# A change to a kernel

A Trainium2 kernel in raw Bass. Each change is traced through the code before it is run; then its result is given, and at the end why.

## The inputs

From the reference program:

~~~python
kernel_name = 'mk_adaln_d1_jaxref_r8_0d29f3'
_drawn_inputs = setup_inputs
def setup_inputs(seed: int=0):
    np.random.seed(seed)
    _w = jnp.asarray
    def _L0_attn_setup():
        import jax, jax.numpy as jnp
        import numpy as np
        EPS = 1.1920929e-07
        def _rms(x):
            return x * jax.lax.rsqrt(jnp.mean(x * x, axis=-1, keepdims=True) + EPS)
        key = jax.random.key(seed)
        k0, k1, k2, k3 = jax.random.split(key, 4)
        B, S, D, DFF = (4, 256, 256, 1024)
        x = jax.random.normal(k0, (B, S, D), dtype=jnp.float32)
        w_qkv = jax.random.normal(k1, (3 * D, D), dtype=jnp.float32) * 0.02
        w_swiglu = jax.random.normal(k2, (2 * DFF, D), dtype=jnp.float32) * 0.02
        w_out = jax.random.normal(k3, (D, DFF), dtype=jnp.float32) * 0.02
        return {'x': x, 'w_qkv': w_qkv, 'w_swiglu': w_swiglu, 'w_out': w_out}
    _L0_attn_in = _L0_attn_setup()
    def _L0_ffn_setup():
        import jax, jax.numpy as jnp
        import numpy as np
        DIM_IN = 256
        DIM_HIDDEN = 1024
        key = jax.random.key(seed)
        k_x, k_g, k_u, k_d = jax.random.split(key, 4)
        s_in = 1.0 / np.sqrt(DIM_IN)
        s_hid = 1.0 / np.sqrt(DIM_HIDDEN)
        x = jax.random.normal(k_x, (4, 256, DIM_IN), dtype=jnp.float32)
        w_gate = jax.random.uniform(k_g, (DIM_HIDDEN, DIM_IN), jnp.float32, -s_in, s_in)
        w_up = jax.random.uniform(k_u, (DIM_HIDDEN, DIM_IN), jnp.float32, -s_in, s_in)
        w_down = jax.random.uniform(k_d, (DIM_IN, DIM_HIDDEN), jnp.float32, -s_hid, s_hid)
        return {'x': x, 'w_gate': w_gate, 'w_up': w_up, 'w_down': w_down}
    _L0_ffn_in = _L0_ffn_setup()
    _L0_c = _w((lambda *s: np.random.randn(*s).astype(np.float32) * 0.05)(1, 256))
    _L0_wmod = _w((lambda *s: np.random.randn(*s).astype(np.float32) * 0.05)(256, 6 * 256) * 256 ** (-0.5))
    _d = {'L0_attn_x': _L0_attn_in['x'], 'L0_attn_w_qkv': _L0_attn_in['w_qkv'], 'L0_attn_w_swiglu': _L0_attn_in['w_swiglu'], 'L0_attn_w_out': _L0_attn_in['w_out'], 'L0_ffn_w_gate': _L0_ffn_in['w_gate'], 'L0_ffn_w_up': _L0_ffn_in['w_up'], 'L0_ffn_w_down': _L0_ffn_in['w_down'], 'L0_c': _L0_c, 'L0_wmod': _L0_wmod}
    _x0 = _d['L0_attn_x']
    _d['L0_attn_x'] = jax.random.normal(jax.random.fold_in(jax.random.key(seed), 1), (1, 2048, 256), dtype=_x0.dtype)
    del _x0
    return _d
def setup_inputs(seed=0):
    import zlib
    import numpy as np
    out = dict(_drawn_inputs(seed))
    spreads = {}
    factors = {'L0_attn_w_qkv': 8.0,
     'L0_attn_w_swiglu': 8.0,
     'L0_attn_w_out': 8.0,
     'L0_ffn_w_gate': 8.0,
     'L0_ffn_w_up': 8.0,
     'L0_ffn_w_down': 8.0}
    for name, (base, spread) in spreads.items():
        noise = np.random.default_rng([zlib.crc32(name.encode()), seed]).standard_normal(out[name].shape)
        drawn = base * np.exp(spread * noise) if base else spread * noise
        out[name] = jnp.asarray(drawn.astype(out[name].dtype))
    for name, factor in factors.items():
        out[name] = (out[name] * factor).astype(out[name].dtype)
    return out
~~~

## The kernel

This version passes the check below. Parts that the changes do not touch are left out, as marked.

~~~python
import concourse.bass as bass
from concourse import mybir
from contextlib import ExitStack
P = 128
S, D, F = 2048, 256, 1024
CH = 512
NC = S // CH
TT = CH // P
KD = D // P
J = F // P
LN_EPS = 1e-05
RMS_EPS = 1.1920929e-07
CUM_EPS = 1e-06
GATE_MIN = 0.25
MIX, FFN = 0, 1
# ... lines 16 to 24 left out
SCAN_IN = {0: 1, 2: 2, 4: 3}
# ... lines 26 to 38 left out
def turn(what, which):
    return TRANSIT.index((what, which))
def adaln_kernel(nc, x_d, c_d, wmod_d, wqkv_d, wmix_up_d, wmix_out_d, wffn_up_d, wffn_down_d, out_d):
# ... lines 42 to 44 left out
    with ctx:
        at = [(nc.sbuf_base + 63) // 64 * 64]
        names = {}
        def place(name, shape, dt, offset=None):
            size = 4
            for n in shape[1:]:
                size *= n
            if offset is None:
                offset = at[0]
                at[0] += (size + 31) // 32 * 32
                assert at[0] <= nc.sbuf_usable_end, (name, at[0])
            names[name] = offset
            return nc.alloc_sbuf_tensor_at(name, shape, dt, offset=offset)
# ... lines 58 to 61 left out
        wqkv_hi, wqkv_lo, wqkv_raw = split_pair("wqkv", [P, 3, KD, D])
        up_hi, up_lo, up_raw, down_hi, down_lo, down_raw = ([None, None] for _ in range(6))
# ... lines 64 to 66 left out
        tok = place("tok", [P, NC, TT, D], f32)
        h_tok = place("h_tok", [P, TT, D], f32)
        hs_tok = place("hs_tok", [P, TT, D], f32)
# ... lines 70 to 75 left out
        q_fm, k_fm, v_fm = (place(n, [P, KD, CH], f32) for n in ("q_fm", "k_fm", "v_fm"))
        sq_q = place("sq_q", [P, KD, CH], f32, offset=names["hs_tok"])
        sq_k = place("sq_k", [P, KD, CH], f32, offset=names["h_tok"])
        sq_k0 = place("sq_k0", [P, KD, CH], f32, offset=names["x2_tok"])
        ss_hi, ss_lo = (place(n, [P, 2, CH], f32r) for n in ("ss_hi", "ss_lo"))
# ... lines 81 to 83 left out
        wmod = place("wmod", [P, KD, 6 * D], f32, offset=names["hid_hi"])
        assert names["hid_lo"] == names["hid_hi"] + HS_SLOTS * CH * 4 and KD * 6 * D == 2 * HS_SLOTS * CH
        mod_scale, mod_shift, gate_tok = (place(n, [P, D], f32) for n in ("mod_scale", "mod_shift", "gate_tok"))
        ident = place("ident", [P, P], f32)
        ones_r = place("ones_r", [P, P], f32r)
        ones = place("ones", [P, P], f32, offset=names["x2_hi"])
        silu_c = place("silu_c", [P, KD], f32)
        silu_c_wide = place("silu_c_wide", [P, KD, P], f32, offset=names["x2_lo"])
# ... lines 92 to 95 left out
        stats = place("stats", [P, TT, 6], f32)
        mean_var = place("mean_var", [P, TT, 2], f32)
        rstd = place("rstd", [P, TT], f32)
        stats2 = place("stats2", [P, TT, 6], f32)
        mean_var2 = place("mean_var2", [P, TT, 2], f32)
        rstd2 = place("rstd2", [P, TT], f32)
        h_sum = place("h_sum", [P, TT], f32)
        h_rms = place("h_rms", [P, TT], f32)
# ... lines 104 to 109 stand in the diff
        gate_ps = [pb(f"gate_ps{n}") for n in range(2)]
        up_ps = [pb(f"up_ps{n}") for n in range(2)]
        out_ps = [pb(f"out_ps{n}") for n in range(KD)]
        tr_ps = [pb(f"tr_ps{n}") for n in range(2)]
        r_q = sq_q[:, 0, :]
        def k_squares(c):
            return sq_k0 if c == 0 else sq_k
# ... lines 117 to 123 stand in the diff
        silu_c_ok, wide_ok = sem("silu_c_ok"), sem("wide_ok")
        mod_ps_ok, mod_ok, col_sb_ok, cols_ok = (sem(n) for n in ("mod_ps_ok", "mod_ok", "col_sb_ok", "cols_ok"))
        sum_full, sum_free = sem("sum_full"), sem("sum_free")
        dve_step, pool_step, act_step = sem("dve_step"), sem("pool_step"), sem("act_step")
        wqkv_hi_ok, wqkv_lo_ok = sem("wqkv_hi_ok"), sem("wqkv_lo_ok")
        w_hi_ok = [sem(f"w_hi_ok{layer}") for layer in (MIX, FFN)]
# ... lines 130 to 141 stand in the diff
            sem(n) for n in ("gate_full", "up_full", "silu_ok", "hid_ok", "hid_hi_ok", "hid_lo_ok", "down_done"))
# ... lines 143 to 154 stand in the diff
                link(engine.tensor_scalar(ss_hi[:, n, :], sq[:, 0, :], 1.0, 0.0, ALU.mult, ALU.add))
                engine.tensor_tensor(ss_lo[:, n, :], sq[:, 0, :], ss_hi[:, n, :].bitcast(f32), ALU.subtract).then_inc(ss_ok, 1)
        def split_lo(engine, wait_ge, layer, j):
            wait_ge(w_hi_ok[layer], 2 * j + 2)
            for hi, lo, raw in ((up_hi, up_lo, up_raw), (down_hi, down_lo, down_raw)):
                engine.tensor_tensor(lo[layer][:, j], raw[layer][:, j], hi[layer][:, j].bitcast(f32), ALU.subtract).then_inc(w_lo_ok[layer][j], 1)
        def y_low(engine, wait_ge, c):
            if c >= 1:
                wait_ge(up_full, J * (BLOCKS.index((MIX, c - 1)) + 1))
            for f in range(KD):
                wait_ge(y_hi_ok, KD * c + f + 1)
                engine.tensor_tensor(y_lo[:, f, :], v_fm[:, f, :], y_hi[:, f, :].bitcast(f32), ALU.subtract).then_inc(y_lo_ok, 1)
        block = ctx.enter_context(nc.Block())
        @block.sync
# ... lines 169 to 183 stand in the diff
            for c in range(2, NC):
                sp.dma_start(tok[:, c], tok_v[:, c]).then_inc(tok_in[c], 16)
            out_v = out_d.rearrange("a (c t p) d -> p (a c) t d", p=P, t=TT)
            for c in range(NC):
                for f in range(2):
                    sp.wait_ge(tr_free[f], turn("back", BLOCKS.index((FFN, c))) + 1)
                    sp.dma_start(out_v[:, c, 2 * f:2 * f + 2], tok[:, c, 2 * f:2 * f + 2]).then_inc(stored, 16)
# ... lines 191 to 209 stand in the diff
                            col = m * D + f * P
                            last = nc.tensor.matmul(up_ps[0][:, m * KD + f:m * KD + f + 1], wmod[:, k, col:col + P],
                                                    silu_c[:, k:k + 1], start=k == 0, stop=k == KD - 1)
                last.then_inc(mod_ps_ok, 1)
            def transit_transpose(what, which, src):
                n = turn(what, which)
                for f in range(KD):
                    if n >= 1:
                        pe.wait_ge(tr_free[f], n)
                    for t in range(TT):
# ... lines 220 to 226 stand in the diff
                transit_transpose("x", c, x2_tok)
            def transit_back(b):
                n = turn("back", b)
                pe.wait_ge(out_taken, KD * (b + 1))
                for g in range(2):
                    pe.wait_ge(tr_free[g], n)
                    for u in range(2):
                        for f in range(KD):
                            col = (u * KD + f) * P
# ... lines 236 to 242 stand in the diff
                    for f in range(KD):
# ... lines 244 to 250 stand in the diff
                        nc.tensor.matmul(tr_ps[f][:, :], wqkv_hi[:, part, k, cols_f], h_hi[:, k, :], start=k == 0, stop=False)
# ... lines 252 to 265 stand in the diff
            def hidden_tile(t):
                b, j = divmod(t, J)
                layer, c = BLOCKS[b]
                src_hi, src_lo = (y_hi, y_lo) if layer == MIX else (x2_hi, x2_lo)
                if j == 0:
                    pe.wait_ge(y_lo_ok if layer == MIX else x2_lo_ok, KD * (c + 1))
# ... lines 272 to 274 left out
                for which, bank, taken, full in ((1, gate_ps[t % 2], silu_ok, gate_full), (0, up_ps[t % 2], hid_ok, up_full)):
                    if t >= 2:
                        pe.wait_ge(taken, t - 1)
                    for k in range(KD):
                        nc.tensor.matmul(bank[:, :], hi[:, j, k, which, :], src_hi[:, k, :], start=k == 0, stop=False)
                        nc.tensor.matmul(bank[:, :], hi[:, j, k, which, :], src_lo[:, k, :], start=False, stop=False)
                        last = nc.tensor.matmul(bank[:, :], lo[:, j, k, which, :], src_hi[:, k, :], start=False, stop=k == KD - 1)
                    last.then_inc(full, 1)
            def down_tile(t):
# ... lines 284 to 292 left out
                for f in range(KD):
                    cols_f = slice(f * P, (f + 1) * P)
                    nc.tensor.matmul(out_ps[f][:, :], hi[:, j, cols_f], hid_hi[:, s, :], start=j == 0, stop=False)
# ... lines 296 to 312 stand in the diff
                b, j = divmod(t, J)
                hidden_tile(t)
                if t >= LAG:
# ... lines 316 to 344 left out
                else:
                    if j == 2:
                        transit_back(b - 1)
                    if j == 6 and BLOCKS[b - 1][0] == MIX:
                        transit_x(BLOCKS[b - 1][1])
            for t in range(NB * J - LAG, NB * J):
                down_tile(t)
# ... lines 352 to 363 stand in the diff
                    act.wait_ge(y_ok, KD * c)
# ... lines 365 to 403 stand in the diff
                    act.wait_ge(den_ok, KD * c + f + 1)
                    nc.scalar.activation(k_fm[:, f, :], q_fm[:, f, :], ACT.Ln).then_inc(ln_ok, 1)
                    act.wait_ge(ln_ok, KD * c + f + 1)
                    nc.scalar.activation(k_fm[:, f, :], k_fm[:, f, :], ACT.Exp, scale=-1.0).then_inc(guess_ok, 1)
            def y_high(c):
                if c >= 1:
                    act.wait_ge(up_full, J * (BLOCKS.index((MIX, c - 1)) + 1))
                for f in range(KD):
# ... lines 412 to 423 stand in the diff
                layer, c = BLOCKS[b]
                if b >= 1:
                    act.wait_ge(tr_full[1], turn("back", b - 1) + 1)
# ... lines 427 to 430 left out
                act.wait_ge(down_done, J * (b + 1))
# ... lines 432 to 434 left out
            def take_x(c):
                n = turn("x", c)
                for f in range(KD):
                    act.wait_ge(tr_full[f], n + 1)
                    nc.scalar.activation(x2_fm[:, f, :], tr_ps[f][:, :], ACT.Identity, scale=cols[:, 4, f:f + 1],
                                         bias=cols[:, 3, f:f + 1]).then_inc(tr_free[f], 1)
# ... lines 441 to 445 left out
            def split_hi(layer, j):
                nc.scalar.activation(up_hi[layer][:, j], up_raw[layer][:, j], ACT.Copy).then_inc(w_hi_ok[layer], 1)
                nc.scalar.activation(down_hi[layer][:, j], down_raw[layer][:, j], ACT.Copy).then_inc(w_hi_ok[layer], 1)
            def silu_tile(t):
# ... lines 450 to 452 left out
                nc.scalar.activation(hid[:, t % 2, :], gate_ps[t % 2][:, :], ACT.Silu).then_inc(silu_ok, 1)
            def hi_tile(t):
                act.wait_ge(hid_ok, t + 1)
                if t >= HS_SLOTS:
                    act.wait_ge(down_done, t - HS_SLOTS + 1)
                nc.scalar.activation(hid_hi[:, t % HS_SLOTS, :], hid[:, t % 2, :], ACT.Copy).then_inc(hid_hi_ok, 1)
            act.wait_ge(c_in, 16)
# ... lines 460 to 485 stand in the diff
                b, j = divmod(t, J)
                if t < NB * J:
                    silu_tile(t)
# ... lines 489 to 492 left out
                if b == 0:
                    if j == 0:
                        take_h(1)
                    if j == 1:
                        take_squares("k", 1)
                        take_squares("q", 1)
                    if j == 2:
                        take_v(1)
# ... lines 501 to 507 stand in the diff
                        exp_q(SCAN_IN[b])
                    if j == SCAN_AT[b] + 3:
                        nc.scalar.preload_act_table_set(LN_EXP)
# ... lines 511 to 540 left out
        def _(dve):
            steps = [0]
            def link(ins):
# ... lines 544 to 549 stand in the diff
                link(last)
                for t in range(TT):
                    last = nc.vector.bn_aggr(mv[:, t, :], st[:, t, :])
                last.then_inc(done, 1)
            def normalise(dst, src, mv, rs, rs_ok, n, done):
                dve.wait_ge(rs_ok, n)
                for t in range(TT):
                    last = nc.vector.tensor_scalar(dst[:, t, :], src[:, t, :], mv[:, t, 0:1], rs[:, t:t + 1], ALU.subtract, ALU.mult)
                last.then_inc(done, 1)
            def ln1_stats(c):
                dve.wait_ge(tok_in[c], 16)
                token_stats(tok[:, c], stats, mean_var, stats_ok)
# ... lines 562 to 598 stand in the diff
                if layer == MIX:
                    dve.wait_ge(resid_ok, c + 1)
                for g in range(2):
                    dve.wait_ge(tr_full[g], n + 1)
                    rows = tok[:, c, 2 * g:2 * g + 2, :].rearrange("p t d -> p (t d)")
                    nc.vector.tensor_tensor(rows, tr_ps[g][:, :], rows, ALU.add).then_inc(tr_free[g], 1)
# ... lines 605 to 614 left out
            def take_x(c):
                for f in range(KD):
                    dve.wait_ge(x2_hi_ok, KD * c + f + 1)
                    nc.vector.tensor_tensor(x2_lo[:, f, :], x2_fm[:, f, :], x2_hi[:, f, :].bitcast(f32), ALU.subtract).then_inc(x2_lo_ok, 1)
            def mul_tile(t):
                dve.wait_ge(silu_ok, t + 1)
                dve.wait_ge(up_full, t + 1)
                nc.vector.tensor_tensor(hid[:, t % 2, :], up_ps[t % 2][:, :], hid[:, t % 2, :], ALU.mult).then_inc(hid_ok, 1)
            def lo_tile(t):
                dve.wait_ge(hid_hi_ok, t + 1)
                s = t % HS_SLOTS
# ... lines 626 to 631 stand in the diff
            link(nc.vector.memset(ones[:, :], 1.0))
            nc.vector.memset(minus_half[:, :], -0.5).then_inc(consts, 1)
# ... lines 634 to 658 stand in the diff
                link(nc.vector.tensor_scalar(dst, src, GATE_MIN, None, ALU.max))
                link(nc.vector.scalar_tensor_tensor(out=dst, in0=src, scalar=-1.0, in1=dst, op0=ALU.mult, op1=ALU.max))
# ... lines 661 to 675 stand in the diff
            link(gate_of(cols[:, 2, :], col_m[:, 2, :], col_t[:, 0, :]))
            link(gate_of(cols[:, 5, :], col_m[:, 5, :], col_t[:, 1, :]))
            nc.vector.tensor_copy(cols[:, 3, :], col_m[:, 3, :])
            nc.vector.tensor_scalar(cols[:, 4, :], col_m[:, 4, :], 1.0, None, ALU.add).then_inc(cols_ok, 1)
            for t in range(NB * J + 1):
# ... lines 681 to 687 left out
                if b in SCAN_IN:
                    c = SCAN_IN[b]
                    if b == 0 and j == 0:
                        take_h(c)
# ... lines 692 to 704 stand in the diff
                    if j < 4:
                        split_lo(nc.vector, dve.wait_ge, MIX, j + 4)
# ... lines 707 to 723 left out
        def _(pool):
            steps = [0]
            def link(ins):
                steps[0] += 1
                ins.then_inc(pool_step, 1)
                pool.wait_ge(pool_step, steps[0])
# ... lines 730 to 732 left out
            def token_rstd(c):
                pool.wait_ge(stats_ok, c + 1)
                power_of(rstd[:, :], mean_var[:, :, 1], 1.0, LN_EPS, rstd_ok)
            def token_rstd2(c):
                pool.wait_ge(stats2_ok, c + 1)
                power_of(rstd2[:, :], mean_var2[:, :, 1], 1.0, LN_EPS, rstd2_ok)
            def token_rms(c):
# ... lines 740 to 746 stand in the diff
                nc.gpsimd.tensor_tensor(h_tok[:, :, :], h_tok[:, :, :], wide, ALU.add).then_inc(h_ok, 1)
            def scale_by_rms(c):
                pool.wait_ge(h_rms_ok, c + 1)
                for t in range(TT):
                    last = nc.gpsimd.tensor_scalar(hs_tok[:, t, :], h_tok[:, t, :], h_rms[:, t:t + 1], 0.0, ALU.mult, ALU.add)
# ... lines 752 to 780 stand in the diff
                if b in PROJECT_IN:
                    c = PROJECT_IN[b]
                    token_rstd(c)
# ... lines 784 to 792 left out
                    sums_of_squares(nc.gpsimd, pool.wait_ge, link, c)
                    if b == 1:
# ... lines 795 to 801 stand in the diff
def kernel(L0_attn_x, L0_attn_w_qkv, L0_attn_w_swiglu, L0_attn_w_out, L0_ffn_w_gate, L0_ffn_w_up, L0_ffn_w_down, L0_c, L0_wmod):
    import numpy as np
# ... lines 804 to 819 left out
    ins = [nc.dram_tensor(n, a.shape, f32, kind="ExternalInput").ap() for n, a in arrays.items()]
# ... lines 821 to 823 left out
~~~

## The check

Each version is built for the chip and then run in the instruction-level simulator with its race detector on. The run must end, and the outputs must be finite and agree with the reference within bounds. A version can fail by a data race, a semaphore race, a deadlock, NaN or inf, wrong values, a read of memory that it has not written, or a refusal by the build. The simulator fills memory that was never written with NaN and refuses most reads of bytes that still belong to an earlier tile. The race detector takes semaphore waits and drains, with what follows from them, as order. Queue order serves between TensorE's matmuls and transposes, except in the row-tile case below; on another engine it does not order a compute instruction's write after an earlier compute instruction's read, whatever the distance. It also counts as data races, when nothing orders them, two engines on one PSUM bank and 32-partition quadrant, reads included; two matmuls from different row tiles of one tiling mode into one bank and quadrant; and two Pool instructions in which different Q7 cores both read or both write the same 16 partitions, the cores being counted from each operand's start partition. A wait on an engine's compute instruction covers its earlier compute instructions. Most reads of SBUF or PSUM bytes last written under another tensor's name are refused, padding included.

## Change 1, to the kernel above

~~~diff
--- before.py
+++ after.py
@@ -104,6 +104,7 @@
         minus_half = place("minus_half", [P, TT], f32)
         one_col = place("one_col", [P, 1], f32)
         eps_col = place("eps_col", [P, 1], f32)
+        ln_eps_col = place("ln_eps_col", [P, 1], f32)
         carry = place("carry", [P, 2, KD], f32)
         def pb(name):
             return ctx.enter_context(nc.psum_tensor(name, [P, CH], f32))
@@ -117,7 +118,8 @@
         def sem(name):
             return ctx.enter_context(nc.semaphore(name))
         c_in, wqkv_in = sem("c_in"), sem("wqkv_in")
-        wmod_in = [sem(f"wmod_in{n}") for n in range(2)]
+        wmod_in = [sem(f"wmod_in{n}") for n in range(4)]
+        tok_first_in = [sem(f"tok_first_in{n}") for n in range(2)]
         tok_in = [sem(f"tok_in{n}") for n in range(NC)]
         up_in, down_in = ([sem(f"{n}_in{layer}") for layer in (MIX, FFN)] for n in ("up", "down"))
         consts, ident_ok, ones_ok = sem("consts"), sem("ident_ok"), sem("ones_ok")
@@ -130,12 +132,15 @@
         w_lo_ok = [[sem(f"w_lo_ok{layer}_{j}") for j in range(J)] for layer in (MIX, FFN)]
         stats_ok, rstd_ok, norm_ok = sem("stats_ok"), sem("rstd_ok"), sem("norm_ok")
         h_ok, h_sum_ok, h_rms_ok, hs_ok = sem("h_ok"), sem("h_sum_ok"), sem("h_rms_ok"), sem("hs_ok")
+        gated_ok = sem("gated_ok")
         resid_ok = sem("resid_ok")
         tr_full = [sem(f"tr_full{n}") for n in range(2)]
         tr_free = [sem(f"tr_free{n}") for n in range(2)]
         h_hi_ok, h_lo_ok = sem("h_hi_ok"), sem("h_lo_ok")
         sq_ok, ss_ok, qkv_ok = sem("sq_ok"), sem("ss_ok"), sem("qkv_ok")
-        rk_ok, rq_ok, kn_ok, qn_ok, w_ok, e_ok = (sem(n) for n in ("rk_ok", "rq_ok", "kn_ok", "qn_ok", "w_ok", "e_ok"))
+        rk_ok, rq_ok, w_ok, e_ok, q_sum_ok = (sem(n) for n in ("rk_ok", "rq_ok", "w_ok", "e_ok", "q_sum_ok"))
+        kn_ok, qn_ok = ([sem(f"{n}{f}") for f in range(KD)] for n in ("kn_ok", "qn_ok"))
+        ng_ok = sem("ng_ok")
         den_ok, ln_ok, guess_ok = sem("den_ok"), sem("ln_ok"), sem("guess_ok")
         y_ok, y_hi_ok, y_lo_ok = (sem(n) for n in ("y_ok", "y_hi_ok", "y_lo_ok"))
         gate_full, up_full, silu_ok, hid_ok, hid_hi_ok, hid_lo_ok, down_done = (
@@ -143,12 +148,16 @@
         out_taken, x2_ok, stats2_ok, rstd2_ok = sem("out_taken"), sem("x2_ok"), sem("stats2_ok"), sem("rstd2_ok")
         x2_fm_ok, x2_hi_ok, x2_lo_ok = sem("x2_fm_ok"), sem("x2_hi_ok"), sem("x2_lo_ok")
         final_ok, stored = sem("final_ok"), sem("stored")
+        def h_ok_at(c, t=TT - 1):
+            return TT * c + t + 1 if c < 2 else TT * 2 + c - 1
+        def norm(engine, wait_ge, what, c, f):
+            wait_ge(rk_ok if what == "k" else rq_ok, c + 1)
+            dst, r, done = (k_fm, k_squares(c)[:, 0, :], kn_ok) if what == "k" else (q_fm, r_q, qn_ok)
+            engine.tensor_tensor(dst[:, f, :], dst[:, f, :], r, ALU.mult).then_inc(done[f], 1)
         def sums_of_squares(engine, wait_ge, link, c):
             for n, (what, sq) in enumerate((("k", k_squares(c)), ("q", sq_q))):
                 for f in range(KD):
                     wait_ge(tr_free[f], turn(what, c) + 1)
-                if c == 1:
-                    wait_ge(sum_full, n + 1)
                 if c >= 2:
                     wait_ge(tr_full[n], turn("s", c - 1) + 1)
                 link(engine.tensor_tensor(sq[:, 0, :], sq[:, 0, :], sq[:, 1, :], ALU.add))
@@ -169,15 +178,19 @@
         def _(sp):
             sp.dma_start(c_sb[:, :], c_d).then_inc(c_in, 16)
             tok_v = x_d.rearrange("a (c t p) d -> p (a c) t d", p=P, t=TT)
-            sp.dma_start(tok[:, 0], tok_v[:, 0]).then_inc(tok_in[0], 16)
-            sp.dma_start(wmod[:, :, 0:2 * D], wmod_d[:, :, 0:2 * D]).then_inc(wmod_in[0], 16)
+            sp.dma_start(wmod[:, :, D:2 * D], wmod_d[:, :, D:2 * D]).then_inc(wmod_in[0], 16)
+            for t in range(0, TT, 2):
+                sp.dma_start(tok[:, 0, t:t + 2], tok_v[:, 0, t:t + 2]).then_inc(tok_first_in[t // 2], 16)
+            sp.dma_start(wmod[:, :, 0:D], wmod_d[:, :, 0:D]).then_inc(wmod_in[1], 16)
             sp.dma_start(wqkv_raw[:, :, :, :], wqkv_d).then_inc(wqkv_in, 16)
-            sp.dma_start(wmod[:, :, 2 * D:6 * D], wmod_d[:, :, 2 * D:6 * D]).then_inc(wmod_in[1], 16)
+            sp.dma_start(wmod[:, :, 2 * D:3 * D], wmod_d[:, :, 2 * D:3 * D]).then_inc(wmod_in[2], 16)
             sp.dma_start(tok[:, 1], tok_v[:, 1]).then_inc(tok_in[1], 16)
+            for js in (slice(0, 2), slice(2, J)):
+                sp.dma_start(up_raw[MIX][:, js], wmix_up_d[:, js]).then_inc(up_in[MIX], 16)
+                sp.dma_start(down_raw[MIX][:, js], wmix_out_d[:, js]).then_inc(down_in[MIX], 16)
+                if js.start == 0:
+                    sp.dma_start(wmod[:, :, 3 * D:6 * D], wmod_d[:, :, 3 * D:6 * D]).then_inc(wmod_in[3], 16)
             half = J // 2
-            for n in range(2):
-                sp.dma_start(up_raw[MIX][:, n * half:(n + 1) * half], wmix_up_d[:, n * half:(n + 1) * half]).then_inc(up_in[MIX], 16)
-            sp.dma_start(down_raw[MIX][:, :, :], wmix_out_d).then_inc(down_in[MIX], 16)
             for n in range(2):
                 sp.dma_start(up_raw[FFN][:, n * half:(n + 1) * half], wffn_up_d[:, n * half:(n + 1) * half]).then_inc(up_in[FFN], 16)
             sp.dma_start(down_raw[FFN][:, :, :], wffn_down_d).then_inc(down_in[FFN], 16)
@@ -191,19 +204,14 @@
             sp.wait_ge(stored, 16 * 2 * NC)
         @block.tensor
         def _(pe):
-            def modulation():
-                pe.wait_ge(wide_ok, KD)
-                pe.wait_ge(wmod_in[0], 16)
-                for m in (1, 0):
-                    for k in range(KD):
-                        last = nc.tensor.matmul(gate_ps[m][:, 0:D], silu_c_wide[:, k, :], wmod[:, k, m * D:(m + 1) * D], start=k == 0, stop=k == KD - 1)
-                    last.then_inc(mod_ps_ok, 1)
-            def modulation_gate():
-                pe.wait_ge(wmod_in[1], 16)
+            def modulation(m, part, bank):
+                pe.wait_ge(wmod_in[part], 16)
                 for k in range(KD):
-                    last = nc.tensor.matmul(up_ps[1][:, 0:D], silu_c_wide[:, k, :], wmod[:, k, 2 * D:3 * D], start=k == 0, stop=k == KD - 1)
+                    last = nc.tensor.matmul(bank[:, 0:D], silu_c_wide[:, k, :], wmod[:, k, m * D:(m + 1) * D], start=k == 0, stop=k == KD - 1)
                 last.then_inc(mod_ps_ok, 1)
             def modulation_columns():
+                pe.wait_ge(wmod_in[2], 16)
+                pe.wait_ge(wmod_in[3], 16)
                 for m in range(2, 6):
                     for f in range(KD):
                         for k in range(KD):
@@ -220,7 +228,7 @@
                         last = nc.tensor.transpose(tr_ps[f][:, t * P:(t + 1) * P], src[:, t, f * P:(f + 1) * P], ident[:, :])
                     last.then_inc(tr_full[f], 1)
             def transit_h(c):
-                pe.wait_ge(hs_ok, c + 1)
+                pe.wait_ge(hs_ok, c + 2)
                 transit_transpose("h", c, hs_tok)
             def transit_x(c):
                 pe.wait_ge(x2_ok, c + 1)
@@ -236,7 +244,7 @@
                             tt = 2 * g + u
                             last = nc.tensor.transpose(tr_ps[g][:, col:col + P], out_fm[:, f, tt * P:(tt + 1) * P], ident[:, :])
                     last.then_inc(tr_full[g], 1)
-            def project(what, c):
+            def project(what, c, tiles=range(KD)):
                 part = PARTS.index(what)
                 n = turn(what, c)
                 if what == "k":
@@ -244,7 +252,7 @@
                         pe.wait_ge(tr_free[f], turn("h", c) + 1)
                 if c == 0:
                     pe.wait_ge(wqkv_lo_ok, part + 1)
-                for f in range(KD):
+                for f in tiles:
                     pe.wait_ge(tr_free[f], n)
                     cols_f = slice(f * P, (f + 1) * P)
                     for k in range(KD):
@@ -252,14 +260,18 @@
                         nc.tensor.matmul(tr_ps[f][:, :], wqkv_hi[:, part, k, cols_f], h_lo[:, k, :], start=False, stop=False)
                         last = nc.tensor.matmul(tr_ps[f][:, :], wqkv_lo[:, part, k, cols_f], h_hi[:, k, :], start=False, stop=k == KD - 1)
                     last.then_inc(tr_full[f], 1)
-            def sum_first(f):
-                pe.wait_ge(ss_ok, f + 1)
-                nc.tensor.matmul(out_ps[f][:, :], ones_r[:, :], ss_hi[:, f, :], start=True, stop=False)
-                nc.tensor.matmul(out_ps[f][:, :], ones_r[:, :], ss_lo[:, f, :], start=False, stop=True).then_inc(sum_full, 1)
+            def sum_first_k():
+                for f in range(KD):
+                    pe.wait_ge(tr_free[f], turn("k", 0) + 1)
+                    last = nc.tensor.matmul(out_ps[0][:, :], ones[:, :], sq_k0[:, f, :], start=f == 0, stop=f == KD - 1)
+                last.then_inc(sum_full, 1)
+            def sum_first_q():
+                pe.wait_ge(q_sum_ok, 1)
+                nc.tensor.matmul(out_ps[1][:, :], ones[:, :], sq_q[:, 0, :], start=True, stop=True).then_inc(sum_full, 1)
             def sums(c):
                 n = turn("s", c)
                 for f in range(2):
-                    pe.wait_ge(ss_ok, 2 * c + f + 1)
+                    pe.wait_ge(ss_ok, 2 * (c - 1) + f + 1)
                     pe.wait_ge(tr_free[f], n)
                     nc.tensor.matmul(tr_ps[f][:, :], ones_r[:, :], ss_hi[:, f, :], start=True, stop=False)
                     nc.tensor.matmul(tr_ps[f][:, :], ones_r[:, :], ss_lo[:, f, :], start=False, stop=True).then_inc(tr_full[f], 1)
@@ -296,17 +308,21 @@
                     nc.tensor.matmul(out_ps[f][:, :], hi[:, j, cols_f], hid_lo[:, s, :], start=False, stop=False)
                     last = nc.tensor.matmul(out_ps[f][:, :], lo[:, j, cols_f], hid_hi[:, s, :], start=False, stop=j == J - 1)
                 last.then_inc(down_done, 1)
-            modulation()
+            pe.wait_ge(wide_ok, KD)
+            modulation(1, 0, gate_ps[1])
+            modulation(0, 1, gate_ps[0])
+            modulation(2, 2, up_ps[1])
             pe.wait_ge(ident_ok, 1)
             transit_h(0)
-            modulation_gate()
             project("k", 0)
-            project("q", 0)
+            project("q", 0, [0])
+            sum_first_k()
+            project("q", 0, [1])
+            project("v", 0, [0])
+            sum_first_q()
+            project("v", 0, [1])
+            modulation_columns()
             pe.wait_ge(ones_ok, 1)
-            sum_first(0)
-            project("v", 0)
-            sum_first(1)
-            modulation_columns()
             pe.wait_ge(mod_ok, 1)
             pe.wait_ge(col_sb_ok, 1)
             for t in range(NB * J):
@@ -352,12 +368,13 @@
             transit_back(NB - 1)
         @block.scalar
         def _(act):
+            act_steps = [0]
             def take_h(c):
                 n = turn("h", c)
                 for f in range(KD):
                     act.wait_ge(tr_full[f], n + 1)
                     nc.scalar.activation(h_hi[:, f, :], tr_ps[f][:, :], ACT.Copy).then_inc(h_hi_ok, 1)
-            def take_squares(what, c):
+            def take_squares(what, c, tiles=range(KD)):
                 dst, sq = (q_fm, sq_q) if what == "q" else (k_fm, k_squares(c))
                 n = turn(what, c)
                 if c >= 1 and what == "q":
@@ -365,39 +382,47 @@
                 if c >= 1 and what == "k":
                     act.wait_ge(y_ok, KD * c)
                     act.wait_ge(resid_ok, c + 1)
-                for f in range(KD):
+                for f in tiles:
                     act.wait_ge(tr_full[f], n + 1)
                     nc.scalar.activation(dst[:, f, :], tr_ps[f][:, :], ACT.Copy).then_inc(qkv_ok, 1)
                     nc.scalar.activation(sq[:, f, :], tr_ps[f][:, :], ACT.Square).then_inc(tr_free[f], 1)
-            def take_v(c):
+            def take_v(c, tiles=range(KD)):
                 n = turn("v", c)
                 if c >= 1:
                     act.wait_ge(y_lo_ok, KD * c)
-                for f in range(KD):
+                for f in tiles:
                     act.wait_ge(tr_full[f], n + 1)
                     nc.scalar.activation(v_fm[:, f, :], tr_ps[f][:, :], ACT.Copy).then_inc(tr_free[f], 1)
-            def rms_factors(c):
-                r_k = k_squares(c)[:, 0, :]
-                for f, r, done in ((0, r_k, rk_ok), (1, r_q, rq_ok)):
-                    if c == 0:
-                        act.wait_ge(sum_full, f + 1)
-                        nc.scalar.activation(r, out_ps[f][:, :], ACT.Ln, scale=1.0 / D, bias=eps_col[:, :]).then_inc(sum_free, 1)
-                        act.wait_ge(sum_free, f + 1)
-                    else:
-                        n = turn("s", c)
-                        act.wait_ge(tr_full[f], n + 1)
-                        nc.scalar.activation(r, tr_ps[f][:, :], ACT.Ln, scale=1.0 / D, bias=eps_col[:, :]).then_inc(tr_free[f], 1)
-                        act.wait_ge(tr_free[f], n + 1)
-                    nc.scalar.activation(r, r, ACT.Exp, scale=-0.5).then_inc(done, 1)
-                    if c == 0 and f == 0:
-                        take_v(0)
+            def rms_factor(c, f):
+                r, done = ((k_squares(c)[:, 0, :], rk_ok), (r_q, rq_ok))[f]
+                if c == 0:
+                    act.wait_ge(sum_full, f + 1)
+                    nc.scalar.activation(r, out_ps[f][:, :], ACT.Ln, scale=1.0 / D, bias=eps_col[:, :]).then_inc(sum_free, 1)
+                    act.wait_ge(sum_free, f + 1)
+                else:
+                    n = turn("s", c)
+                    act.wait_ge(tr_full[f], n + 1)
+                    nc.scalar.activation(r, tr_ps[f][:, :], ACT.Ln, scale=1.0 / D, bias=eps_col[:, :]).then_inc(tr_free[f], 1)
+                    act.wait_ge(tr_free[f], n + 1)
+                nc.scalar.activation(r, r, ACT.Exp, scale=-0.5).then_inc(done, 1)
+            def token_power(dst, src, by, plus, done):
+                nc.scalar.activation(dst, src, ACT.Ln, scale=by, bias=plus).then_inc(act_step, 1)
+                act_steps[0] += 1
+                act.wait_ge(act_step, act_steps[0])
+                nc.scalar.activation(dst, dst, ACT.Exp, scale=-0.5).then_inc(done, 1)
+            def token_rstd(c):
+                act.wait_ge(stats_ok, c + 1)
+                token_power(rstd[:, :], mean_var[:, :, 1], 1.0, ln_eps_col[:, :], rstd_ok)
+            def token_rms(c):
+                act.wait_ge(h_sum_ok, c + 1)
+                token_power(h_rms[:, :], h_sum[:, :], 1.0 / D, eps_col[:, :], h_rms_ok)
             def exp_k(c):
                 for f in range(KD):
-                    act.wait_ge(kn_ok, KD * c + f + 1)
+                    act.wait_ge(kn_ok[f], c + 1)
                     nc.scalar.activation(k_fm[:, f, :], k_fm[:, f, :], ACT.Exp).then_inc(w_ok, 1)
             def exp_q(c):
                 for f in range(KD):
-                    act.wait_ge(qn_ok, KD * c + f + 1)
+                    act.wait_ge(qn_ok[f], c + 1)
                     nc.scalar.activation(q_fm[:, f, :], q_fm[:, f, :], ACT.Exp, scale=-1.0).then_inc(e_ok, 1)
             def recip_guess(c):
                 for f in range(KD):
@@ -412,12 +437,11 @@
                     act.wait_ge(y_ok, KD * c + f + 1)
                     nc.scalar.activation(y_hi[:, f, :], v_fm[:, f, :], ACT.Copy).then_inc(y_hi_ok, 1)
             def h_squares(c):
-                act.wait_ge(h_ok, 1 if c == 0 else c + 2)
                 if c >= 1:
-                    act.wait_ge(qn_ok, KD * c)
+                    for f in range(KD):
+                        act.wait_ge(qn_ok[f], c)
                 for t in range(TT):
-                    if c == 0 and t == TT // 2:
-                        act.wait_ge(h_ok, 2)
+                    act.wait_ge(h_ok, h_ok_at(c, t))
                     last = nc.scalar.activation(hs_tok[:, t, :], h_tok[:, t, :], ACT.Square, accum_out=h_sum[:, t:t + 1])
                 last.then_inc(h_sum_ok, 1)
             def take_out(b):
@@ -460,26 +484,38 @@
             nc.scalar.activation(silu_c[:, :], c_sb[:, :], ACT.Silu).then_inc(silu_c_ok, 1)
             nc.scalar.preload_act_table_set(LN_EXP)
             act.wait_ge(consts, 1)
+            token_rstd(0)
             h_squares(0)
+            token_rms(0)
+            act.wait_ge(h_rms_ok, 1)
+            for t in range(TT // 2, TT):
+                last = nc.scalar.activation(hs_tok[:, t, :], h_tok[:, t, :], ACT.Copy, scale=h_rms[:, t:t + 1])
+            last.then_inc(hs_ok, 1)
             act.wait_ge(wqkv_in, 16)
             for part in range(3):
                 nc.scalar.activation(wqkv_hi[:, part], wqkv_raw[:, part], ACT.Copy).then_inc(wqkv_hi_ok, 1)
             take_h(0)
+            token_rstd(1)
             take_squares("k", 0)
-            take_squares("q", 0)
-            rms_factors(0)
+            take_squares("q", 0, [0])
+            rms_factor(0, 0)
+            take_squares("q", 0, [1])
+            take_v(0, [0])
             exp_k(0)
+            rms_factor(0, 1)
+            take_v(0, [1])
             exp_q(0)
+            act.wait_ge(up_in[MIX], 32)
+            act.wait_ge(down_in[MIX], 32)
+            for j in range(J // 2):
+                split_hi(MIX, j)
             act.wait_ge(mod_ps_ok, 4)
             nc.scalar.activation(col_sb[:, 2 * KD:], up_ps[0][:, 2 * KD:6 * KD], ACT.Copy).then_inc(col_sb_ok, 1)
-            act.wait_ge(up_in[MIX], 32)
-            act.wait_ge(down_in[MIX], 16)
-            for j in range(J // 2):
-                split_hi(MIX, j)
             recip_guess(0)
+            h_squares(1)
+            token_rms(1)
             nc.scalar.preload_act_table_set(SILU)
             y_high(0)
-            h_squares(1)
             for j in range(J // 2, J):
                 split_hi(MIX, j)
             for t in range(NB * J + 1):
@@ -501,7 +537,8 @@
                 if b in SCAN_IN:
                     if j == SCAN_AT[b]:
                         nc.scalar.preload_act_table_set(LN_EXP)
-                        rms_factors(SCAN_IN[b])
+                        rms_factor(SCAN_IN[b], 0)
+                        rms_factor(SCAN_IN[b], 1)
                     if j == SCAN_AT[b] + 1:
                         nc.scalar.preload_act_table_set(LN_EXP)
                         exp_k(SCAN_IN[b])
@@ -544,6 +581,23 @@
                 steps[0] += 1
                 ins.then_inc(dve_step, 1)
                 dve.wait_ge(dve_step, steps[0])
+            def later(ins):
+                steps[0] += 1
+                ins.then_inc(dve_step, 1)
+            def settle():
+                dve.wait_ge(dve_step, steps[0])
+            def modulated_norm(c):
+                for t in range(TT):
+                    later(nc.vector.scalar_tensor_tensor(out=h_tok[:, t, :], in0=tok[:, c, t, :], scalar=mean_var[:, t, 0:1],
+                                                         in1=mod_scale[:, :], op0=ALU.subtract, op1=ALU.mult))
+                if c == 0:
+                    dve.wait_ge(mod_ps_ok, 2)
+                    later(nc.vector.tensor_copy(mod_shift[:, :], gate_ps[0][:, 0:D]))
+                settle()
+                dve.wait_ge(rstd_ok, c + 1)
+                for t in range(TT):
+                    nc.vector.scalar_tensor_tensor(out=h_tok[:, t, :], in0=h_tok[:, t, :], scalar=rstd[:, t:t + 1],
+                                                   in1=mod_shift[:, :], op0=ALU.mult, op1=ALU.add).then_inc(h_ok, 1)
             def token_stats(src, st, mv, done):
                 for t in range(TT):
                     last = nc.vector.bn_stats(st[:, t, :], src[:, t, :])
@@ -562,37 +616,36 @@
             def ln1_normalise(c):
                 dve.wait_ge(resid_ok, c)
                 if c >= 2:
-                    dve.wait_ge(kn_ok, KD * c)
+                    for f in range(KD):
+                        dve.wait_ge(kn_ok[f], c)
                 normalise(h_tok, tok[:, c], mean_var, rstd, rstd_ok, c + 1, norm_ok)
             def take_h(c):
                 for f in range(KD):
                     dve.wait_ge(h_hi_ok, KD * c + f + 1)
                     nc.vector.tensor_tensor(h_lo[:, f, :], tr_ps[f][:, :], h_hi[:, f, :].bitcast(f32), ALU.subtract).then_inc(tr_free[f], 1)
-            def k_norm(c):
-                dve.wait_ge(rk_ok, c + 1)
-                r_k = k_squares(c)[:, 0, :]
-                for f in range(KD):
-                    nc.vector.tensor_tensor(k_fm[:, f, :], k_fm[:, f, :], r_k, ALU.mult).then_inc(kn_ok, 1)
             def scan(c, f):
                 dve.wait_ge(w_ok, KD * c + f + 1)
-                link(nc.vector.tensor_tensor(v_fm[:, f, :], v_fm[:, f, :], k_fm[:, f, :], ALU.mult))
+                dve.wait_ge(tr_free[f], turn("v", c) + 1)
+                link(nc.vector.scalar_tensor_tensor(out=v_fm[:, f, :], in0=v_fm[:, f, :], scalar=-1.0, in1=k_fm[:, f, :],
+                                                    op0=ALU.mult, op1=ALU.mult))
                 link(nc.vector.tensor_tensor_scan(k_fm[:, f, :], one_col[:, :].to_broadcast([P, CH]), k_fm[:, f, :],
                                                   carry[:, 0, f:f + 1], ALU.mult, ALU.add))
                 link(nc.vector.tensor_tensor_scan(v_fm[:, f, :], one_col[:, :].to_broadcast([P, CH]), v_fm[:, f, :],
                                                   carry[:, 1, f:f + 1], ALU.mult, ALU.add))
-                nc.vector.tensor_copy(carry[:, 0, f:f + 1], k_fm[:, f, CH - 1:CH])
-                link(nc.vector.tensor_copy(carry[:, 1, f:f + 1], v_fm[:, f, CH - 1:CH]))
+                later(nc.vector.tensor_copy(carry[:, 0, f:f + 1], k_fm[:, f, CH - 1:CH]))
+                later(nc.vector.tensor_copy(carry[:, 1, f:f + 1], v_fm[:, f, CH - 1:CH]))
             def denominator(c, f):
                 dve.wait_ge(e_ok, KD * c + f + 1)
                 nc.vector.scalar_tensor_tensor(out=q_fm[:, f, :], in0=q_fm[:, f, :], scalar=1.0, in1=k_fm[:, f, :],
                                                op0=ALU.add, op1=ALU.mult).then_inc(den_ok, 1)
-            def reciprocal(c, f):
+            def newton_factor(c, f):
                 dve.wait_ge(guess_ok, KD * c + f + 1)
-                link(nc.vector.tensor_tensor(q_fm[:, f, :], q_fm[:, f, :], k_fm[:, f, :], ALU.mult))
-                link(nc.vector.scalar_tensor_tensor(out=q_fm[:, f, :], in0=q_fm[:, f, :], scalar=-2.0, in1=k_fm[:, f, :],
-                                                    op0=ALU.add, op1=ALU.mult))
-                nc.vector.scalar_tensor_tensor(out=v_fm[:, f, :], in0=v_fm[:, f, :], scalar=-1.0, in1=q_fm[:, f, :],
-                                               op0=ALU.mult, op1=ALU.mult).then_inc(y_ok, 1)
+                later(nc.vector.tensor_tensor(q_fm[:, f, :], q_fm[:, f, :], k_fm[:, f, :], ALU.mult))
+            def quotient(c, f):
+                dve.wait_ge(ng_ok, KD * c + f + 1)
+                settle()
+                nc.vector.scalar_tensor_tensor(out=v_fm[:, f, :], in0=q_fm[:, f, :], scalar=-2.0, in1=v_fm[:, f, :],
+                                               op0=ALU.add, op1=ALU.mult).then_inc(y_ok, 1)
             def take_back(b):
                 layer, c = BLOCKS[b]
                 n = turn("back", b)
@@ -626,6 +679,7 @@
                 nc.vector.tensor_tensor(hid_lo[:, s, :], hid[:, t % 2, :], hid_hi[:, s, :].bitcast(f32), ALU.subtract).then_inc(hid_lo_ok, 1)
             nc.vector.memset(one_col[:, :], 1.0)
             nc.vector.memset(eps_col[:, :], RMS_EPS)
+            nc.vector.memset(ln_eps_col[:, :], LN_EPS)
             nc.vector.memset(carry[:, 0, :], CUM_EPS)
             nc.vector.memset(carry[:, 1, :], 0.0)
             nc.vector.memset(ones_r[:, :].bitcast(f32), 1.0).then_inc(ones_ok, 1)
@@ -634,25 +688,23 @@
             dve.wait_ge(silu_c_ok, 1)
             for k in range(KD):
                 nc.vector.tensor_scalar(silu_c_wide[:, k, :], ones[:, :], silu_c[:, k:k + 1], None, ALU.mult).then_inc(wide_ok, 1)
-            dve.wait_ge(tok_in[0], 16)
-            token_stats(tok[:, 0], stats, mean_var, stats_ok)
-            normalise(h_tok, tok[:, 0], mean_var, rstd, rstd_ok, 1, norm_ok)
+            for t in range(TT):
+                if t % 2 == 0:
+                    dve.wait_ge(tok_first_in[t // 2], 16)
+                later(nc.vector.bn_stats(stats[:, t, :], tok[:, 0, t, :]))
+            settle()
+            for t in range(TT):
+                last = nc.vector.bn_aggr(mean_var[:, t, :], stats[:, t, :])
+            last.then_inc(stats_ok, 1)
             dve.wait_ge(mod_ps_ok, 1)
-            link(nc.vector.tensor_scalar(mod_scale[:, :], gate_ps[1][:, 0:D], 1.0, None, ALU.add))
-            for g in range(2):
-                half_h = h_tok[:, g * TT // 2:(g + 1) * TT // 2, :]
-                link(nc.vector.tensor_tensor(half_h, half_h, mod_scale[:, :].unsqueeze(1).to_broadcast([P, TT // 2, D]), ALU.mult))
-                if g == 0:
-                    dve.wait_ge(mod_ps_ok, 2)
-                    link(nc.vector.tensor_copy(mod_shift[:, :], gate_ps[0][:, 0:D]))
-                nc.vector.tensor_tensor(half_h, half_h, mod_shift[:, :].unsqueeze(1).to_broadcast([P, TT // 2, D]), ALU.add).then_inc(h_ok, 1)
+            later(nc.vector.tensor_scalar(mod_scale[:, :], gate_ps[1][:, 0:D], 1.0, None, ALU.add))
+            settle()
+            dve.wait_ge(stats_ok, 1)
+            modulated_norm(0)
             dve.wait_ge(h_rms_ok, 1)
-            for t in range(TT):
+            for t in range(TT // 2):
                 last = nc.vector.tensor_scalar(hs_tok[:, t, :], h_tok[:, t, :], h_rms[:, t:t + 1], None, ALU.mult)
             last.then_inc(hs_ok, 1)
-            for part in range(3):
-                dve.wait_ge(wqkv_hi_ok, part + 1)
-                nc.vector.tensor_tensor(wqkv_lo[:, part], wqkv_raw[:, part], wqkv_hi[:, part].bitcast(f32), ALU.subtract).then_inc(wqkv_lo_ok, 1)
             take_h(0)
             def gate_of(dst, src, tmp):
                 link(nc.vector.tensor_scalar(tmp, src, 0.0, 2.0, ALU.is_ge, ALU.mult))
@@ -661,15 +713,26 @@
                 return nc.vector.scalar_tensor_tensor(out=dst, in0=tmp, scalar=-1.0, in1=dst, op0=ALU.add, op1=ALU.mult)
             dve.wait_ge(mod_ps_ok, 3)
             gate_of(gate_tok[:, :], up_ps[1][:, 0:D], out_fm[:, 0, 0:D]).then_inc(mod_ok, 1)
+            dve.wait_ge(hs_ok, 2)
+            dve.wait_ge(mod_ok, 1)
+            nc.vector.tensor_tensor(h_tok[:, :, :], h_tok[:, :, :], gate_tok[:, :].unsqueeze(1).to_broadcast([P, TT, D]),
+                                    ALU.mult).then_inc(gated_ok, 1)
             ln1_stats(1)
-            sums_of_squares(nc.vector, dve.wait_ge, link, 0)
-            ln1_normalise(1)
-            k_norm(0)
+            dve.wait_ge(resid_ok, 1)
+            dve.wait_ge(stats_ok, 2)
+            modulated_norm(1)
             for f in range(KD):
-                scan(0, f)
-                denominator(0, f)
+                dve.wait_ge(tr_free[f], turn("q", 0) + 1)
+            nc.vector.tensor_tensor(sq_q[:, 0, :], sq_q[:, 0, :], sq_q[:, 1, :], ALU.add).then_inc(q_sum_ok, 1)
+            norm(nc.vector, dve.wait_ge, "k", 0, 0)
+            scan(0, 0)
+            norm(nc.vector, dve.wait_ge, "q", 0, 1)
+            scan(0, 1)
+            denominator(0, 0)
+            denominator(0, 1)
             for f in range(KD):
-                reciprocal(0, f)
+                newton_factor(0, f)
+                quotient(0, f)
             y_low(nc.vector, dve.wait_ge, 0)
             dve.wait_ge(col_sb_ok, 1)
             col_m = col_sb[:, :].rearrange("p (m f) -> p m f", f=KD)
@@ -692,13 +755,15 @@
                     if b == 0 and j == 1:
                         sums_of_squares(nc.vector, dve.wait_ge, link, c)
                     if j == SCAN_AT[b]:
-                        k_norm(c)
+                        norm(nc.vector, dve.wait_ge, "k", c, 0)
+                        norm(nc.vector, dve.wait_ge, "q", c, 1)
                     for f in range(KD):
                         if j == SCAN_AT[b] + 1 + f:
                             scan(c, f)
                             denominator(c, f)
                         if j == SCAN_AT[b] + 3:
-                            reciprocal(c, f)
+                            newton_factor(c, f)
+                            quotient(c, f)
                 if j == J - 1 and b + 1 in PROJECT_IN:
                     ln1_stats(PROJECT_IN[b + 1])
                 if b == 0:
@@ -740,7 +805,7 @@
                 pool.wait_ge(h_sum_ok, c + 1)
                 power_of(h_rms[:, :], h_sum[:, :], 1.0 / D, RMS_EPS, h_rms_ok)
             def modulate(c):
-                pool.wait_ge(norm_ok, c + 1)
+                pool.wait_ge(norm_ok, c - 1)
                 wide = mod_scale[:, :].unsqueeze(1).to_broadcast([P, TT, D])
                 link(nc.gpsimd.tensor_tensor(h_tok[:, :, :], h_tok[:, :, :], wide, ALU.mult))
                 wide = mod_shift[:, :].unsqueeze(1).to_broadcast([P, TT, D])
@@ -752,29 +817,30 @@
                 last.then_inc(hs_ok, 1)
             def residual(c):
                 pool.wait_ge(mod_ok, 1)
-                pool.wait_ge(hs_ok, c + 1)
+                pool.wait_ge(hs_ok, c + 2)
                 wide = gate_tok[:, :].unsqueeze(1).to_broadcast([P, TT, D])
                 link(nc.gpsimd.tensor_tensor(h_tok[:, :, :], h_tok[:, :, :], wide, ALU.mult))
                 nc.gpsimd.tensor_tensor(tok[:, c], tok[:, c], h_tok[:, :, :], ALU.add).then_inc(resid_ok, 1)
-            def q_norm(c):
-                pool.wait_ge(rq_ok, c + 1)
-                for f in range(KD):
-                    nc.gpsimd.tensor_tensor(q_fm[:, f, :], q_fm[:, f, :], r_q, ALU.mult).then_inc(qn_ok, 1)
+            def guess_times_num(c):
+                for f in range(KD):
+                    pool.wait_ge(guess_ok, KD * c + f + 1)
+                    nc.gpsimd.tensor_tensor(v_fm[:, f, :], v_fm[:, f, :], k_fm[:, f, :], ALU.mult).then_inc(ng_ok, 1)
             link(nc.gpsimd.memset(ident[:, :], 0.0))
             nc.gpsimd.affine_select(out=ident[:, :], in_=ident[:, :], compare_op=ALU.not_equal, fill=1.0, base=0,
                                     pattern=[[-1, P]], channel_multiplier=1).then_inc(ident_ok, 1)
             pool.wait_ge(consts, 1)
-            token_rstd(0)
-            token_rms(0)
-            residual(0)
-            token_rstd(1)
-            q_norm(0)
+            for part in range(3):
+                pool.wait_ge(wqkv_hi_ok, part + 1)
+                nc.gpsimd.tensor_tensor(wqkv_lo[:, part], wqkv_raw[:, part], wqkv_hi[:, part].bitcast(f32), ALU.subtract).then_inc(wqkv_lo_ok, 1)
+            pool.wait_ge(gated_ok, 1)
+            nc.gpsimd.tensor_tensor(tok[:, 0], tok[:, 0], h_tok[:, :, :], ALU.add).then_inc(resid_ok, 1)
+            norm(nc.gpsimd, pool.wait_ge, "k", 0, 1)
+            norm(nc.gpsimd, pool.wait_ge, "q", 0, 0)
             split_lo(nc.gpsimd, pool.wait_ge, MIX, 0)
-            modulate(1)
+            guess_times_num(0)
             split_lo(nc.gpsimd, pool.wait_ge, MIX, 1)
+            scale_by_rms(1)
             split_lo(nc.gpsimd, pool.wait_ge, MIX, 2)
-            token_rms(1)
-            scale_by_rms(1)
             split_lo(nc.gpsimd, pool.wait_ge, MIX, 3)
             residual(1)
             for b in range(NB):
@@ -795,7 +861,9 @@
                         for j in range(4, J):
                             split_lo(nc.gpsimd, pool.wait_ge, FFN, j)
                 elif b in SCAN_IN:
-                    q_norm(SCAN_IN[b])
+                    norm(nc.gpsimd, pool.wait_ge, "k", SCAN_IN[b], 1)
+                    norm(nc.gpsimd, pool.wait_ge, "q", SCAN_IN[b], 0)
+                    guess_times_num(SCAN_IN[b])
                     y_low(nc.gpsimd, pool.wait_ge, SCAN_IN[b])
                 if b not in PROJECT_IN and b >= 1 and BLOCKS[b - 1][0] == MIX:
                     token_rstd2(BLOCKS[b - 1][1])
~~~

### Trace

1. The diff in order.
 - New `ln_eps_col` [P,1].
 - `wmod_in` becomes four semaphores. `tok_first_in`, `gated_ok`, `q_sum_ok` and `ng_ok` are new. `kn_ok` and `qn_ok` are split per f.
 - New `h_ok_at` and `norm`. `sums_of_squares` drops its `sum_full` wait.
 - The DMA order and pieces change for `wmod`, `tok[:,0]` and the MIX weights.
 - PE: modulation goes bank by bank, the `hs_ok` threshold is c+2, `project` takes `tiles`, chunk 0 sums use f32 `ones` into `out_ps`, and the `ss_ok` count shifts.
 - Act: `rms_factor`, `token_power` for `rstd`/`h_rms` of chunks 0 and 1, half of `hs_tok`, and a reordered prologue.
 - DVE: `later`/`settle`, `modulated_norm`, a negated numerator scan, `newton_factor`/`quotient`, and the gated product of chunk 0.
 - Pool: the `wqkv_lo` split, the residual add, two of the norms, and `guess_times_num`.

2. Constants and space. `ln_eps_col` is memset before the `minus_half` memset that increments `consts`. Act waits `consts` before `token_rstd(0)`, and a wait on an engine's compute instruction covers its earlier compute instructions. The column takes 32 bytes. The full total cannot be formed because placement lines are left out.

3. DMA pieces. `wmod` arrives as D:2D, 0:D, 2D:3D, 3D:6D on semaphores 0..3. `modulation(1,0,…)`, `(0,1,…)` and `(2,2,…)` wait on 0, 1 and 2 for exactly those columns. `modulation_columns` waits on 2 and 3 for m=2..5. MIX weights give `up_in` 32 and `down_in` 32, and Act waits for both totals. No partial count is used.

4. First statistics. `tok_first_in[0]` guards t=0,1 and `[1]` guards t=2,3. `settle()` separates bn_stats from bn_aggr. Does DVE read `mean_var` too early? `dve.wait_ge(stats_ok, 1)` precedes `modulated_norm(0)`. `mod_scale` is settled, and `mod_shift` is copied after `mod_ps_ok` 2 and settled. While PE writes `gate_ps[0]`, DVE reads `gate_ps[1]`, a different bank.

5. `h_ok` counts. Chunk 0 gives 1..4 and chunk 1 gives 5..8. Pool's `modulate(2)` gives 9, and `h_ok_at(2)` = 8+1 = 9. Could Pool's increment stand in for a DVE one? `modulate(2)` waits `norm_ok` 1, which DVE issues after `modulated_norm(1)`, so no. For c=3 the values are 10 and `norm_ok` 2.

6. `hs_tok`, chunk 0. Act squares into all four t. `token_rms(0)` waits `h_sum_ok` 1. After `h_rms_ok` 1, Act writes t=2,3 and DVE writes t=0,1, each incrementing `hs_ok`. PE needs 2, so both are required. Chunk 1 reaches 3 from Pool, whose increment follows `h_rms_ok` 2, and that follows both earlier ones. The Copy with scale `h_rms[:, t:t+1]` is the ACTIVATE form func(scale·in+bias), and the Trainium skill on ScalarE allows a [128,1] pointer scale.

7. Residual, chunk 0. DVE multiplies `h_tok` by the gate after `hs_ok` 2 and `mod_ok` 1, so all `h_tok` readers have finished. Pool adds after `gated_ok`. `modulated_norm(1)` rewrites `h_tok` after `resid_ok` 1, closing Pool's read. `mean_var` is rewritten by `ln1_stats(1)`. Its readers were DVE (settled) and Act, whose read ended before the `rstd_ok` 1 that DVE waited on. The `stats` reads by bn_aggr closed at `stats_ok` 1.

8. Can Act overwrite `rstd` while DVE still reads chunk 0's? `token_rstd(1)` waits `stats_ok` 2, an increment issued after those DVE reads. `h_rms` for chunk 1 follows `h_ok` 8 on the DVE side. On the Act side it follows `tr_full`, through `hs_ok` 2.

9. Transit banks. PE runs k, then q[0], `sum_first_k`, q[1], v[0], `sum_first_q`, v[1]. Each `project` tile waits `tr_free[f] >= n`, so its bank is evacuated. `sum_first_k` waits both k frees, and the Square incrementing `tr_free` wrote `sq_k0`. `ones` was written before `wide_ok`, which PE waited on. `out_ps[0]` gets start at f=0 and stop at f=1, and `out_ps[1]` gets a single matmul. `down_tile` starts those banks only after `col_sb_ok`, which Act increments after both Ln reads.

10. In-place `sq_q`. DVE adds into `sq_q[:,0]` after both q frees, then increments `q_sum_ok`. PE reads and increments `sum_full` to 2, and only then does Act write `r_q`. `r_k` follows `sum_full` 1. `h_squares(1)` overwrites the alias `hs_tok` only after `qn_ok[0]` and `qn_ok[1]` reach 1, covering Pool's and DVE's reads of `r_q`.

11. Deadlock, prologue. Act's `token_rstd(1)` needs DVE's `ln1_stats(1)`. That needs `take_h(0)` (fed by Act already), `mod_ps_ok` 3, `hs_ok` 2 and `tok_in[1]`, all earlier. `exp_k(0)` needs DVE's norm k0, after `modulated_norm(1)` (needs `resid_ok` 1, `rstd_ok` 2) and q squares. It also needs Pool's norm k1. `scan(0,0)` needs `w_ok` 1 and v[0], both issued before or within `exp_k`. DVE's norm q1 needs `rq_ok`, from `rms_factor(0,1)` after `exp_k`. `scan(0,1)` needs v[1], next on Act. `exp_q` needs Pool's q0 norm and DVE's q1 norm. No cycle.

12. Deadlock, later. Pool's `split_lo(0)` needs `w_hi_ok` 2. Act issues `split_hi` before `recip_guess(0)`, waiting only on DMAs. Then `guess_times_num(0)` precedes `scale_by_rms(1)`, so `y_high(0)` is not starved. Within blocks Pool does its norms, then `guess_times_num`, then `y_low`. From Pool, `quotient` needs only `ng_ok`, before `y_low`'s wait for `y_hi_ok`. That closes blocks 0, 2 and 4.

13. Removed links in `scan`. The carry copies use `later`. Act may overwrite `k_fm` only after `den_ok`, a later DVE increment covering the copies. Pool overwrites `v_fm` after `guess_ok`, which follows it. The next chunk's carry read comes after `link`, whose total includes the copies. `scan` now waits `tr_free[f]` at turn v + 1, replacing the order lost when `take_v` moved.

14. Arithmetic. The scan holds −num with carry seeded 0. With guess g, Pool forms −num·g, DVE forms den·g, and `quotient` gives (den·g−2)(−num·g) = num·g(2−den·g). Each chunk is negated alike, so the carry agrees. `k_fm` is read by both engines. The next overwrite waits `y_ok`, which follows `ng_ok` and `settle()`. `modulated_norm` computes (x−mean)(1+scale)·rstd+shift, as intended.

15. Shared sums. `ss_hi` is first used at c=1, so PE's count 2(c−1)+f+1 is 1,2 and later 3..6. The dropped `sum_full` wait protected a read that no longer exists. `ln1_normalise(2)` waits both `kn_ok[f]` ≥ 2 before overwriting `sq_k`'s bytes.

16. `act_step` is now incremented four times. Any use in unprinted Act lines cannot be judged, and no printed line shows one.

17. Weighing: no fault follows from the printed lines. The riskiest new access is Pool's in-place write of `v_fm` beside DVE's carry copies, closed by `pool.wait_ge(guess_ok, KD * c + f + 1)` through `den_ok`. The forecast is a pass, with the left-out aliasing and `act_step` uses as residual risk.

Verdict before the run: it passes the check (chance of passing: 83 in 100).

### Result

The version passed the check.

## Why change 1 passed

A near version failed with a semaphore race:

~~~text
SemaphoreRace: DVE (I-2753) waits for semaphore $106 tok_in0 >= 16, which can be met by SP (I-118) (incremented it to 16) and also by SP (I-119) (incremented it to 32): on hardware the wait may pass after either.
~~~

From that version to this one:

~~~diff
--- before.py
+++ after.py
@@ -120,4 +120,5 @@
         c_in, wqkv_in = sem("c_in"), sem("wqkv_in")
         wmod_in = [sem(f"wmod_in{n}") for n in range(4)]
+        tok_first_in = [sem(f"tok_first_in{n}") for n in range(2)]
         tok_in = [sem(f"tok_in{n}") for n in range(NC)]
         up_in, down_in = ([sem(f"{n}_in{layer}") for layer in (MIX, FFN)] for n in ("up", "down"))
@@ -180,5 +181,5 @@
             sp.dma_start(wmod[:, :, D:2 * D], wmod_d[:, :, D:2 * D]).then_inc(wmod_in[0], 16)
             for t in range(0, TT, 2):
-                sp.dma_start(tok[:, 0, t:t + 2], tok_v[:, 0, t:t + 2]).then_inc(tok_in[0], 16)
+                sp.dma_start(tok[:, 0, t:t + 2], tok_v[:, 0, t:t + 2]).then_inc(tok_first_in[t // 2], 16)
             sp.dma_start(wmod[:, :, 0:D], wmod_d[:, :, 0:D]).then_inc(wmod_in[1], 16)
             sp.dma_start(wqkv_raw[:, :, :, :], wqkv_d).then_inc(wqkv_in, 16)
@@ -623,12 +624,11 @@
                     dve.wait_ge(h_hi_ok, KD * c + f + 1)
                     nc.vector.tensor_tensor(h_lo[:, f, :], tr_ps[f][:, :], h_hi[:, f, :].bitcast(f32), ALU.subtract).then_inc(tr_free[f], 1)
-            def scan_w(c, f):
+            def scan(c, f):
                 dve.wait_ge(w_ok, KD * c + f + 1)
+                dve.wait_ge(tr_free[f], turn("v", c) + 1)
                 link(nc.vector.scalar_tensor_tensor(out=v_fm[:, f, :], in0=v_fm[:, f, :], scalar=-1.0, in1=k_fm[:, f, :],
                                                     op0=ALU.mult, op1=ALU.mult))
                 link(nc.vector.tensor_tensor_scan(k_fm[:, f, :], one_col[:, :].to_broadcast([P, CH]), k_fm[:, f, :],
                                                   carry[:, 0, f:f + 1], ALU.mult, ALU.add))
-            def scan(c, f):
-                scan_w(c, f)
                 link(nc.vector.tensor_tensor_scan(v_fm[:, f, :], one_col[:, :].to_broadcast([P, CH]), v_fm[:, f, :],
                                                   carry[:, 1, f:f + 1], ALU.mult, ALU.add))
@@ -691,5 +691,5 @@
             for t in range(TT):
                 if t % 2 == 0:
-                    dve.wait_ge(tok_in[0], 16 * (t // 2 + 1))
+                    dve.wait_ge(tok_first_in[t // 2], 16)
                 later(nc.vector.bn_stats(stats[:, t, :], tok[:, 0, t, :]))
             settle()
~~~

Two DMAs load `tok[:, 0]`, and DVE reads the first half before it needs the second. That is where order could most easily break. In the near version both DMAs incremented `tok_in[0]`, and DVE waited `16 * (t // 2 + 1)`. The message says the wait for 16 can be met by SP (I-118) or by SP (I-119). The rule comes from the message, and the Trainium skill's DMA page agrees: in-flight DMAs that share a semaphore can fill each other's count, because their engines finish independently.

Here each piece has its own semaphore. `tok_first_in[t // 2]` gets one increment of 16, and `dve.wait_ge(tok_first_in[t // 2], 16)` at t=0 and t=2 can be met only by its own load. The MIX weights still share `up_in[MIX]` and `down_in[MIX]`, but Act waits for the full 32 on each.

A second exposed place is `v_fm[:, 1]`. Act issues `take_v(0, [1])` after `exp_k(0)`, so `w_ok` 2 does not cover that copy. `dve.wait_ge(tr_free[f], turn("v", c) + 1)` does. The near version's `scan` lacked that wait, so a data race there is likely (not run, as the semaphore race was reported first).

On a chip. No chip run of this version is shown, and a pass in the simulator leaves that open.

The trace in hindsight. The forecast was right. Step 4 paired `tok_first_in[0]` with t=0,1 and `[1]` with t=2,3, and step 3 found that the shared weight semaphores are awaited only at 32. Together these close the semaphore risk, though step 4 does not name the hazard of a shared count. Step 13 closed the moved `take_v` with the `tr_free[f]` wait. Recounted: `h_ok` 9 and 10 for chunks 2 and 3, `ss_ok` 1,2 then 3..6, and four `act_step` increments all hold. The result settles, for the simulator, the doubts of steps 2, 16 and 17 about the space total, unprinted `act_step` uses and left-out aliasing; those rested on left-out lines.

To carry over. When one load is split so that a consumer can start on the first piece, check that each intermediate wait has a semaphore only that piece increments; a shared one is sound only when awaited at its full total, or when each increment that the wait does not count is ordered after the wait or after the increments that it counts. When a producer is moved later on its queue, check that the consumer's wait still covers it.
